# A change to a kernel

A Trainium2 kernel in raw Bass. Each change is traced through the code before it is run; then its result is given, and at the end why.

## The inputs

From the reference program:

~~~python
kernel_name = 'mk_early_fusion_d1_tok_img1024_r4_02913f'
~~~

The reference program's inputs, by name, type and shape:

~~~text
x: float32 [8, 256, 256, 3]
txt: float32 [8, 128, 256]
L0_tok_ccm: float32 [3, 3]
L0_tok_ccm_bias: float32 [3]
L0_tok_shifts: float32 [3, 16]
L0_tok_slopes: float32 [3, 16]
L0_tok_conv_w: float32 [3, 1]
L0_tok_conv_b: float32 [1]
L0_attn_W_DKV: float32 [256, 64]
L0_attn_W_UK: float32 [64, 256]
L0_attn_W_UV: float32 [64, 256]
L0_attn_W_UQ: float32 [256, 256]
L0_attn_W_O: float32 [256, 256]
L0_ffn_router_w: float32 [256, 8]
L0_ffn_w1: float32 [8, 256, 1024]
L0_ffn_w2: float32 [8, 1024, 256]
L0_ffn_bias: float32 [1, 1, 256]
~~~

## The kernel

This version passes the check below. Parts that the changes do not touch are left out, as marked.

~~~python
from contextlib import ExitStack
import numpy as np
import concourse.bass as bass
from concourse import mybir
F32 = mybir.dt.float32
F32R = mybir.dt.float32r
BF16 = mybir.dt.bfloat16
I32 = mybir.dt.int32
U32 = mybir.dt.uint32
ALU = mybir.AluOpType
ACT = mybir.ActivationFunctionType
AX_X = mybir.AxisListType.X
P = 128
B = 8
NT = 3
T = NT * P
DIM = 256
KC = DIM // P
LAT = 64
HEADS = 16
HD = DIM // HEADS
HALF = HEADS // 2
CH = 3
PTS = 16
E = 8
TOPK = 2
FFN = 1024
FC = FFN // P
TILES = B * NT
CAP = TILES * P // E
CT = CAP // P
SLOTS = TOPK * E * CAP
EPS = 1e-5
SCALE = 1.0 / np.sqrt(HD)
MASKED = -1.0e30
Q_PARTS = (0, 0, 0, 1, 1, 2)
K_PARTS = (0, 1, 2, 0, 1, 0)
MROW = len(Q_PARTS) * HD
MPARTS = 2
SROWS = MROW + MPARTS
GH = 4
BANK_TILES = ((0, 2), (1,))
NW = KC * FFN
TOKENS = B * T
OUT_ROWS = TOKENS + P
ROW = DIM + 4
ROUTER_STEPS = 29
RANK_STEP = 14
FAR = float(1 << 20)
NPRM = 9 + 3 + 48 + 48 + 3 + 1 + DIM
MAT_UK = KC * P + KC * DIM
MAT_WO = MAT_UK + 2 * DIM
NMAT = MAT_WO + KC * DIM + KC * E
def rows_to_all(ap, n):
    return bass.AP(tensor=ap.tensor, offset=ap.offset, ap=[[0, P], [1, n]])
def build(nc, x, txt, params, mats, w1, w2, out):
    slot_rows = nc.dram_tensor("slot_rows", [SLOTS, ROW], F32, kind="Internal").ap()
    with ExitStack() as ctx:
        def sb(name, shape, dt=F32, where=None):
            return (where or ctx).enter_context(nc.sbuf_tensor(name, shape, dt))
        banks = [ctx.enter_context(nc.psum_tensor(f"bank{i}", [P, 512], F32)) for i in range(2)]
        s_bank = ctx.enter_context(nc.psum_tensor("s_bank", [P, 3, 512], F32))
        t_bank = ctx.enter_context(nc.psum_tensor("t_bank", [P, 3, 512], F32))
        ident = sb("ident", [P, P])
        wr = [sb(f"wr{i}", [P, NW]) for i in range(2)]
        w_in = [ctx.enter_context(nc.semaphore(f"w_in{i}")) for i in range(2)]
        sent = [ctx.enter_context(nc.semaphore(f"sent{q}")) for q in range(2)]
        sent_last = ctx.enter_context(nc.semaphore("sent_last"))
        res_out = ctx.enter_context(nc.semaphore("res_out"))
        common = (ident, banks, s_bank, t_bank, sb)
        routed = (sent, sent_last, res_out)
        front(nc, common, wr, w_in, routed, x, txt, params, mats, w1, w2, slot_rows, out)
        experts(nc, common, wr, w_in, routed, w1, w2, slot_rows, out)
def front(nc, common, wr, w_in, routed, x, txt, params, mats, w1, w2, slot_rows, out):
    ident, banks, s_bank, t_bank, sb = common
    sent, sent_last, res_out = routed
    IT = NT - 1
    W = DIM
    KE = TOPK * E
    NG = 2
    FIRST, LAST = -1, 2 * B + 4
    def live(b):
        return 0 <= b < B
    def turn_live(n):
        return 0 <= n < 2 * B
    def late(b):
        return 2 <= b < B
    with ExitStack() as own:
        def buf(name, shape, dt=F32):
            return sb(name, shape, dt, own)
        def sem(name):
            return own.enter_context(nc.semaphore(name))
        hid = buf("hid", [P, B, NT, DIM])
# ... lines 94 to 100 left out
        flag_i = buf("flag_i", [1, 1], I32)
        prm = buf("prm", [P, NPRM])
        bias = prm[:, NPRM - DIM:NPRM]
# ... lines 104 to 107 left out
        conv_t = prm[:, 108:111]
        convb_t = prm[:, 111:112]
        curve_w = buf("curve_w", [P, CH * PTS])
        minus_s = buf("minus_s", [P, CH])
        warm = buf("warm", [P, NT])
        less = buf("less", [P, MPARTS * HALF * T // P], BF16)
        mat = buf("mat", [P, NMAT])
        dkv = mat[:, 0:KC * P].rearrange("p (c n) -> p c n", c=KC)
        uq = mat[:, KC * P:KC * P + KC * DIM].rearrange("p (c n) -> p c n", c=KC)
        uk = mat[:, MAT_UK:MAT_UK + DIM]
        uv = mat[:, MAT_UK + DIM:MAT_WO]
        wo = mat[:, MAT_WO:MAT_WO + KC * DIM].rearrange("p (c n) -> p c n", c=KC)
        rw = mat[:, MAT_WO + KC * DIM:NMAT].rearrange("p (c e) -> p c e", c=KC)
        xin = [wr[q][:, 0:CH * IT * W].rearrange("p (c j w) -> p c j w", j=IT, c=CH) for q in range(2)]
        acc = wr[0][:, IT * W * CH:NW].rearrange("p (j w) -> p j w", j=IT)
        g = buf("g", [P, CH, IT, W])
        r = buf("r", [P, CH, IT, W])
        stats = buf("stats", [P, NT, 6])
        mv = buf("mv", [P, NT, 2])
        ve = buf("ve", [P, NT])
        rstd = buf("rstd", [P, NT])
        xn = buf("xn", [P, NT, DIM])
        xnT = buf("xnT", [P, KC, T])
        ckvT = buf("ckvT", [P, T])
        part = [[buf(f"part{k}{i}", [P, T], BF16) for i in range(3)] for k in range(4)]
        qs = [[buf(f"qs{q}{h}", [SROWS, HALF, T], BF16) for h in range(2)] for q in range(2)]
        ks = [[buf(f"ks{q}{h}", [SROWS, HALF, T], BF16) for h in range(2)] for q in range(2)]
        vb = [buf(f"vb{q}", [P, NT, HEADS, 32]) for q in range(2)]
        mx = buf("mx", [P, NG, NT, GH])
        ms = buf("ms", [P, NG, NT, MPARTS, GH], BF16)
        mT = buf("mT", [MPARTS * GH, NG, T], BF16)
        pt = buf("pt", [P, 4, 2, 2 * T])
        cx = buf("cx", [P, NG, T])
        rs = buf("rs", [P, NG, NT, GH])
        cxn = [buf(f"cxn{q}", [P, NT, P]) for q in range(2)]
        cn = buf("cn", [P, KC, T])
        tri = buf("tri", [P, P], BF16)
        ones = buf("ones", [P, P], BF16)
        iota_i = buf("iota_i", [P, TOPK, E], I32)
        base_i = buf("base_i", [P, TOPK, E], I32)
        iota_e = buf("iota_e", [P, TOPK, E])
        base = buf("base", [P, TOPK, E])
        token = buf("token", [P, TILES + 1], I32)
        empty = buf("empty", [P, 1, ROW])
        stats2 = buf("stats2", [P, NT, 6])
        mv2 = buf("mv2", [P, NT, 2])
        ve2 = buf("ve2", [P, NT])
        rstd2 = buf("rstd2", [P, NT])
        row = [buf(f"row{q}", [P, NT, ROW]) for q in range(2)]
        rowT = buf("rowT", [P, KC, T])
        logits = buf("logits", [P, NT, E])
        top = buf("top", [P, NT, 8])
        top_i = buf("top_i", [P, NT, 8], U32)
        top_f = buf("top_f", [P, NT, TOPK])
        shifted = buf("shifted", [P, NT, E])
        expd = buf("expd", [P, NT, E])
        ssum = buf("ssum", [P, NT])
        rsum = buf("rsum", [P, NT])
        etop = buf("etop", [P, NT, TOPK])
        oh = buf("oh", [P, NT, TOPK, E])
        ohb = buf("ohb", [P, NT, KE], BF16)
        seen = buf("seen", [P, NT + 1, KE], BF16)
        pick = buf("pick", [P, NT, TOPK, E])
        ranked = buf("ranked", [P, NT, TOPK, E])
        rank = buf("rank", [P, NT, TOPK])
        first = buf("first", [P, NT, TOPK])
        full = buf("full", [P, NT, TOPK])
        slot_f = buf("slot_f", [P, NT, TOPK])
        slot_i = [buf(f"slot_i{q}", [P, NT, TOPK], I32) for q in range(2)]
        consts = sem("consts")
        masks = sem("masks")
        ones_made = sem("ones_made")
        minus_made = sem("minus_made")
        minus_in = sem("minus_in")
        curve_made = sem("curve_made")
        warm_made = sem("warm_made")
        stack_soft = sem("stack_soft")
        routes_ready = sem("routes_ready")
        prm_in = sem("prm_in")
        mats_in = sem("mats_in")
        rest_in = sem("rest_in")
        text_in = [sem(f"text_in{i}") for i in range(2)]
        x_in = [sem(f"x_in{q}") for q in range(2)]
        empty_made = sem("empty_made")
        zeroed = sem("zeroed")
# ... lines 193 to 255 left out
        PIECES = 4
        def logit_bank(b):
            return C[:, T:T + NT * E] if b < B - 2 else s_bank[:, 0, 0:NT * E]
        def rank_bank(b):
            return C[:, T:T + NT * KE] if b < B - 2 else s_bank[:, 1, 0:NT * KE]
        def project_bank(b, k):
            return s_bank[:, 2, :] if b == B - 1 and k else M[0]
        def rows_bank(b, c):
            return M[1] if b == B - 1 and c else M[0]
        EARLY = 2
        EARLY_ORDER = (((0, 0), (1, 0), (2, 0), (0, 1), (1, 1), (3, 0), (0, 2), (1, 2), (2, 1), (3, 1), (2, 2), (3, 2)),
                       tuple((k, i) for half in ((0, 1), (2, 3)) for i in range(3) for k in half))
        EARLY_BANKS = (("s0", "s1", "s2", "t0"), (1, "C", 1, "C"))
        def bank_of(key):
            if key == "C":
                return C
            return M[key] if key in (0, 1) else (s_bank if key[0] == "s" else t_bank)[:, int(key[1]), :]
        def qk_step(b, k, stage):
            return 12 * b + (EARLY_ORDER[b].index((k, stage)) if b < EARLY else 3 * k + stage) + 1
        def part_made(b, k, stage):
            if b == 0:
                mine = [(kk, i) for kk, i in EARLY_ORDER[0] if kk % 2 == k % 2]
                return (part_dve if k % 2 else part_sb), mine.index((k, stage)) + 1
            return part_sb, qk_step(b, k, stage) - 6
        def part_key(b, k):
            return EARLY_BANKS[b][k] if b < EARLY else 1
        def stack_count(b, half):
            return 16 * (NL * (b + 1) - (len(K_PARTS) if half == 0 else 0))
        def stack(queue, b, k, stage, landed=None):
            half, s = k // 2, k % 2
            dst = (ks if s else qs)[b % 2][half]
            queue.wait_ge(*part_made(b, k, stage))
            if b >= 2 and stage == 0:
                queue.wait_ge(t_ready, 12 * (2 * (b - 2) + half + 1))
            for at, piece in enumerate(K_PARTS if s else Q_PARTS):
                if piece == stage:
                    queue.dma_start(dst[at:MROW:len(Q_PARTS)], part[k][stage][:, :]).then_inc(landed or stack_in[half], 16)
        block = own.enter_context(nc.Block())
        @block.sync
        def _(sp):
            def load_x(b):
                if b >= 2:
                    sp.wait_ge(g_step, 6 * (b - 2) + 6)
                sp.dma_start(xin[b % 2].rearrange("p c j w -> p (c j w)"), x[b]).then_inc(x_in[b % 2], 16)
            def empty_rows(i):
                if i == 0:
                    sp.wait_ge(empty_made, 3)
                    sp.dma_start(out[TOKENS:OUT_ROWS, :], empty[:, 0, 0:DIM]).then_inc(zeroed, 16)
                share = SLOTS // P // PIECES
                flat = slot_rows.rearrange("(a p) d -> p a d", p=P)
                sp.dma_start(flat[:, i * share:(i + 1) * share, :],
                             empty[:, :, :].to_broadcast([P, share, ROW])).then_inc(zeroed, 16)
            def store(b):
                if b < B - 1:
                    sp.wait_ge(res_done, b + 1)
                else:
                    sp.wait_ge(res_last, 1)
                sp.dma_start(out[b * T:(b + 1) * T, :].rearrange("(t p) d -> p t d", p=P),
                             hid[:, b, :, :]).then_inc(res_out, 16)
            load_x(0)
            sp.wait_ge(x_in[0], 16)
            sp.dma_start(mat[:, 0:MAT_WO], mats[:, 0:MAT_WO]).then_inc(mats_in, 16)
            load_x(1)
            sp.dma_start(mat[:, MAT_WO:NMAT], mats[:, MAT_WO:NMAT]).then_inc(rest_in, 16)
            sp.dma_start(hid[:, 1:B, NT - 1, :], txt[1:B].rearrange("b p d -> p b d")).then_inc(text_in[1], 16)
            load_x(2)
            for i in range(3):
                stack(sp, 0, 0, i)
            for i in range(3):
                for k in (2, 3):
                    stack(sp, 0, k, i)
            for n in range(FIRST, LAST):
                b = n // 2
                if n % 2 == 0:
                    if b + 1 == 1:
                        for i in range(3):
                            for k in (2, 3):
                                stack(sp, 1, k, i)
                    elif live(b + 1):
                        for i in range(3):
                            stack(sp, b + 1, 3, i)
                    if live(b + 2) and live(b + 4):
                        load_x(b + 4)
                    if live(b - 2):
                        store(b - 2)
                    if b + 2 == B:
                        sp.wait_ge(tok_done, B)
                        for i, w in enumerate(weight_layouts(w1, w2, 0)):
                            sp.dma_start(wr[i][:, :].rearrange("p (c f) -> p c f", f=w.shape[2]),
                                         w).then_inc(w_in[i], 16)
                else:
                    if b + 2 == 1:
                        for i in range(3):
                            for k in (0, 1):
                                stack(sp, 1, k, i)
                        load_x(3)
                    elif live(b + 2):
                        for k in range(3):
                            for i in range(3):
                                stack(sp, b + 2, k, i)
                if 0 <= n < PIECES:
                    empty_rows(n)
            for i in range(2):
                sp.wait_ge(w_in[i], 16)
            sp.wait_ge(zeroed, 16 * (PIECES + 1))
        @block.gpsimd
        def _(pool):
            pool.memset(ident[:, :], 0.0).then_inc(consts, 1)
            pool.memset(eps_t[:, :], EPS).then_inc(consts, 1)
            pool.memset(neg_half[:, :], -0.5).then_inc(consts, 1)
            pool.wait_ge(consts, 3)
            pool.affine_select(out=ident[:, :], in_=ident[:, :], compare_op=ALU.not_equal, fill=1.0, base=0,
                               pattern=[[-1, P]], channel_multiplier=1).then_inc(consts, 1)
            pool.wait_ge(consts, 4)
            pool.tensor_copy(ident_b[:, :], ident[:, :]).then_inc(consts, 1)
            pool.memset(less[:, :], -1.0).then_inc(minus_made, 1)
            pool.memset(minus_b[:, :], 0.0).then_inc(masks, 1)
            pool.memset(mask_q[:, :], 0.0).then_inc(masks, 1)
            pool.memset(mask_k[:, :], 0.0).then_inc(masks, 1)
            pool.wait_ge(masks, 3)
            pool.affine_select(out=minus_b[:, :], in_=minus_b[:, :], compare_op=ALU.not_equal, fill=-1.0, base=0,
                               pattern=[[-1, P]], channel_multiplier=1).then_inc(masks, 1)
            pool.affine_select(out=mask_q[:, :], in_=mask_q[:, :], compare_op=ALU.is_ge, fill=MASKED, base=0,
                               pattern=[[-1, P]], channel_multiplier=1).then_inc(masks, 1)
            pool.affine_select(out=mask_k[:, :], in_=mask_k[:, :], compare_op=ALU.is_ge, fill=MASKED, base=0,
                               pattern=[[1, P]], channel_multiplier=-1).then_inc(masks, 1)
            pool.wait_ge(prm_in, 16)
            pool.tensor_scalar(minus_s[:, :], shift_t.rearrange("p (c n) -> p c n", c=CH)[:, :, 0], -1.0, None,
                               ALU.mult).then_inc(shifts_made, 1)
            for c in range(CH):
                pool.tensor_scalar(curve_w[:, c * PTS:(c + 1) * PTS], slope_t[:, c * PTS:(c + 1) * PTS],
                                   conv_t[:, c:c + 1], None, ALU.mult).then_inc(curve_made, 1)
            pool.memset(empty[:, :, :], 0.0).then_inc(empty_made, 1)
            pool.iota(token[:, :], pattern=[[P, TILES + 1]], base=0, channel_multiplier=1).then_inc(empty_made, 1)
            pool.wait_ge(empty_made, 2)
            pool.tensor_copy(empty[:, 0, DIM:DIM + 1].bitcast(I32), token[:, TILES:TILES + 1]).then_inc(empty_made, 1)
            pool.wait_ge(empty_made, 3)
            for q in range(2):
                pool.memset(vb[q][:, :, :, HD:2 * HD], 1.0).then_inc(ones_made, 1)
            pool.wait_ge(ones_made, 2)
            def rstds(b):
                pool.wait_ge(var_done, NT * b + NT)
                pool.tensor_tensor(ve[:, :], mv[:, :, 1], eps_t[:, :], ALU.add).then_inc(ve_done, 1)
                pool.wait_ge(ve_done, b + 1)
                pool.tensor_tensor(rstd[:, :], ve[:, :], neg_half[:, :], ALU.pow).then_inc(rstd_done, 1)
            def rstds2(b):
                pool.wait_ge(var2_done, NT * b + NT)
                pool.tensor_tensor(ve2[:, :], mv2[:, :, 1], eps_t[:, :], ALU.add).then_inc(ve2_done, 1)
                pool.wait_ge(ve2_done, b + 1)
                pool.tensor_tensor(rstd2[:, :], ve2[:, :], neg_half[:, :], ALU.pow).then_inc(rstd2_done, 1)
            def residual(b):
                pool.wait_ge(row_done, (NT + 1) * b + NT + 1)
                pool.tensor_tensor(hid[:, b, :, :], hid[:, b, :, :],
                                   bias.rearrange("p (o d) -> p o d", o=1).to_broadcast([P, NT, DIM]),
                                   ALU.add).then_inc(res_done, 1)
            def send(b, i):
                q, (k, t) = b % 2, divmod(i, NT)
                pool.indirect_dma_start(
                    out=slot_rows, out_offset=bass.IndirectOffsetOnAxis(ap=slot_i[q][:, t, k:k + 1], axis=0),
                    in_=row[q][:, t, :], in_offset=None, bounds_check=SLOTS - 1,
                    oob_is_err=False).then_inc(sent_last if b == B - 1 and k else sent[q], 16)
            def paced(n, p):
                if turn_live(n):
                    pool.wait_ge(exp_done, 3 * (4 * n + p) + 1)
            rstds(0)
            pool.memset(tri[:, :], 1.0).then_inc(routes_ready, 1)
            pool.memset(ones[:, :], 1.0).then_inc(routes_ready, 1)
            pool.memset(seen[:, :, :], 0.0).then_inc(routes_ready, 1)
            pool.iota(iota_i[:, :, :], pattern=[[0, TOPK], [1, E]], base=0,
                      channel_multiplier=0).then_inc(routes_ready, 1)
            pool.iota(base_i[:, :, :], pattern=[[E * CAP, TOPK], [CAP, E]], base=0,
                      channel_multiplier=0).then_inc(routes_ready, 1)
            for q in range(2):
                pool.memset(row[q][:, :, DIM + 1 + TOPK:ROW], 0.0).then_inc(routes_ready, 1)
            pool.wait_ge(routes_ready, 7)
            pool.affine_select(out=tri[:, :], in_=tri[:, :], compare_op=ALU.is_gt, fill=0.0, base=0,
                               pattern=[[1, P]], channel_multiplier=-1).then_inc(routes_ready, 1)
            pool.tensor_copy(iota_e[:, :, :], iota_i[:, :, :]).then_inc(routes_ready, 1)
            pool.tensor_copy(base[:, :, :], base_i[:, :, :]).then_inc(routes_ready, 1)
# ... lines 435 to 437 left out
            for n in range(FIRST, LAST):
# ... lines 439 to 450 left out
                else:
                    if live(b - 1):
                        rstds2(b - 1)
                    if b == 2:
                        pool.wait_ge(zeroed, 16 * (PIECES + 1))
# ... lines 456 to 471 left out
        def _(pe):
# ... lines 473 to 558 left out
            def project(b, k):
# ... lines 560 to 562 left out
                for at, t in enumerate((0, 1) if k == 0 else (2,)):
                    for c in range(KC):
                        mm = pe.matmul(dst[:, at * DIM:(at + 1) * DIM], cn[:, c, t * P:(t + 1) * P], wo[:, c, :],
# ... lines 566 to 598 left out
            def token_values(b, i, bank):
                take(bank, v_sb, 2 * b + i + 1)
                for at, t in enumerate((0, 1) if i == 0 else (2,)):
                    mm = pe.matmul(M[bank][:, at * DIM:(at + 1) * DIM], ckvT[:, t * P:(t + 1) * P], uv[:, :],
# ... lines 603 to 612 left out
            def router(b):
# ... lines 614 to 616 left out
                for t in range(NT):
                    for c in range(KC):
                        mm = pe.matmul(dst[:, t * E:(t + 1) * E], rowT[:, c, t * P:(t + 1) * P], rw[:, c, :],
# ... lines 620 to 751 left out
        def _(act):
# ... lines 753 to 821 left out
            def token_values(b, i, bank):
# ... lines 823 to 825 left out
                tiles = slice(0, 2) if i == 0 else slice(2, 3)
                src = M[bank][:, 0:(2 - i) * DIM].rearrange("p (t h d) -> p t h d", h=HEADS, d=HD)
                act.activation(vb[b % 2][:, tiles, :, 0:HD], src, ACT.Copy).then_inc(v_sb, 1)
# ... lines 829 to 930 left out
        def _(dve):
# ... lines 932 to 957 left out
            def normalise(n, grp):
# ... lines 959 to 963 left out
                by = rs[:, grp, :, :].rearrange("p j (h o) -> p j h o", o=1).to_broadcast([P, NT, GH, HD])
                dve.tensor_tensor(dst, src, by, ALU.mult).then_inc(cxn_done, 1)
            def residual(b, k):
                dve.wait_ge(wo_ps, 2 * b + k + 1)
                tiles = slice(0, 2) if k == 0 else slice(2, 3)
                src = project_bank(b, k)[:, 0:(2 - k) * DIM].rearrange("p (t d) -> p t d", d=DIM)
                dve.tensor_tensor(hid[:, b, tiles, :], hid[:, b, tiles, :], src, ALU.add).then_inc(hid_add, 1)
            def colours(b, i):
# ... lines 972 to 976 left out
                dve.scalar_tensor_tensor(out=g[:, d, :, :], in0=xin[b % 2][:, c, :, :],
                                         scalar=ccm_t[:, c * CH + d:c * CH + d + 1], in1=g[:, d, :, :],
                                         op0=ALU.mult, op1=ALU.add).then_inc(g_step, 1)
            def curve(b, channels=range(CH)):
                for c in channels:
                    dve.wait_ge(relu_done, CH * b + c + 1)
                    if c == 0:
                        dve.tensor_scalar(acc, r[:, 0, :, :], curve_w[:, 0:1], convb_t[:, 0:1],
                                          ALU.mult, ALU.add).then_inc(acc_step, 1)
                    else:
                        dve.wait_ge(acc_step, CH * b + c)
                        dve.scalar_tensor_tensor(out=acc, in0=r[:, c, :, :],
                                                 scalar=curve_w[:, c * PTS:c * PTS + 1], in1=acc,
                                                 op0=ALU.mult, op1=ALU.add).then_inc(acc_step, 1)
            def curve_rest(b):
                dve.wait_ge(acc_step, CH * b + CH)
                dve.sem_inc(passed, 1)
                with dve.If(more_points):
                    with dve.Fori(1, PTS) as i:
# ... lines 996 to 999 left out
                        for c in range(CH):
                            dve.wait_ge(more_step, done + CH + c)
                            dve.scalar_tensor_tensor(out=acc, in0=r[:, c, :, :],
                                                     scalar=curve_w[:, bass.ds(c * PTS + i, 1)], in1=acc,
                                                     op0=ALU.mult, op1=ALU.add).then_inc(more_step, 1)
# ... lines 1005 to 1037 left out
            def scaled2(b):
# ... lines 1039 to 1042 left out
                for t in range(NT):
                    dve.tensor_scalar(row[q][:, t, 0:DIM], hid[:, b, t, :], mv2[:, t, 0:1], rstd2[:, t:t + 1],
                                      ALU.subtract, ALU.mult).then_inc(row_done, 1)
                dve.tensor_copy(row[q][:, :, DIM:DIM + 1].bitcast(I32),
                                token[:, NT * b:NT * b + NT].rearrange("p (t o) -> p t o", o=1)).then_inc(row_done, 1)
            def choose(b):
# ... lines 1049 to 1053 left out
                dve.tensor_tensor(shifted[:, :, :], logits[:, :, :], top[:, :, 0:1].to_broadcast([P, NT, E]),
# ... lines 1055 to 1063 left out
            def mark(b):
                dve.wait_ge(step, steps[0])
                then(dve.tensor_copy(top_f[:, :, :], top_i[:, :, 0:TOPK]))
                for c in range(TOPK):
                    then(dve.tensor_tensor(oh[:, :, c, :], iota_e[:, 0:1, :].to_broadcast([P, NT, E]),
                                           top_f[:, :, c:c + 1].to_broadcast([P, NT, E]), ALU.is_equal), c == 1)
                then(dve.tensor_copy(ohb[:, :, :], oh[:, :, :, :].rearrange("p t k e -> p t (k e)")))
                for t in range(NT):
                    ins = dve.tensor_tensor(seen[:, t + 1, :], seen[:, t, :], ohb[:, t, :], ALU.add)
# ... lines 1073 to 1076 left out
            def weigh(b):
                q = b % 2
                dve.wait_ge(gate_exp, b + 1)
                then(dve.tensor_reduce(ssum[:, :], expd[:, :, :], AX_X, ALU.add), False)
# ... lines 1081 to 1083 left out
                then(dve.tensor_reduce(etop[:, :, :], pick[:, :, :, :], AX_X, ALU.add))
                then(dve.tensor_tensor(row[q][:, :, DIM + 1:DIM + 1 + TOPK], etop[:, :, :],
                                       rsum[:, :].rearrange("p (t o) -> p t o", o=1).to_broadcast([P, NT, TOPK]),
                                       ALU.mult), False)
                for t in range(NT):
                    then(dve.tensor_tensor(pick[:, t, :, :], base[:, :, :], oh[:, t, :, :], ALU.mult), t == NT - 1)
                then(dve.tensor_reduce(first[:, :, :], pick[:, :, :, :], AX_X, ALU.add), False)
                dve.wait_ge(rank_ps, b + 1)
                then(dve.tensor_copy(seen[:, 0, :], seen[:, NT, :]), False)
            def place(b):
                q = b % 2
                then(dve.tensor_reduce(rank[:, :, :], ranked[:, :, :, :], AX_X, ALU.add))
                then(dve.tensor_scalar(full[:, :, :], rank[:, :, :], float(CAP), FAR, ALU.is_ge, ALU.mult), False)
                then(dve.tensor_tensor(slot_f[:, :, :], rank[:, :, :], first[:, :, :], ALU.add))
                then(dve.tensor_tensor(slot_f[:, :, :], slot_f[:, :, :], full[:, :, :], ALU.add))
# ... lines 1099 to 1108 left out
            def last_residual(b):
                dve.wait_ge(row_done, (NT + 1) * b + NT + 1)
                dve.tensor_tensor(hid[:, b, :, :], hid[:, b, :, :],
                                  bias.rearrange("p (o d) -> p o d", o=1).to_broadcast([P, NT, DIM]),
                                  ALU.add).then_inc(res_last, 1)
# ... lines 1114 to 1214 left out
    return bank[:, i, T:T + P], w
def pair_region(bank, j):
    w = (j + 1) * P
    if j == 2:
        return bank[:, 0:2, 0:w]
    if j == 1:
        return bank[:, 2, :].rearrange("p (i c) -> p i c", i=2)
    return bank[:, 0:2, T:T + P]
def weight_layouts(w1, w2, e):
    return w1[e].rearrange("(c p) f -> p c f", p=P), w2[e].rearrange("(c p) d -> p c d", p=P)
def experts(nc, common, wr, w_in, routed, w1, w2, slot_rows, out):
    ident, banks, s_bank, t_bank, sb = common
    sent, sent_last, res_out = routed
    U = TOPK * E
    NX = 4
    with ExitStack() as own:
        def buf(name, shape, dt=F32):
            return sb(name, shape, dt, own)
        def sem(name):
            return own.enter_context(nc.semaphore(name))
        wh = [[buf(f"wh{i}{q}", [P, NW], F32R) for q in range(2)] for i in range(2)]
        wl = [[buf(f"wl{i}{q}", [P, NW], F32R) for q in range(2)] for i in range(2)]
        xr = [buf(f"xr{i}", [P, CT, ROW]) for i in range(NX)]
        xh = [buf(f"xh{k}", [P, KC, CAP], F32R) for k in range(TOPK)]
        xl = [buf(f"xl{k}", [P, KC, CAP], F32R) for k in range(TOPK)]
        h = [buf(f"h{i}", [P, CAP]) for i in range(2)]
        hh = buf("hh", [P, FC, CAP], F32R)
        hl = buf("hl", [P, FC, CAP], F32R)
        yo = [buf(f"yo{k}", [P, CT, DIM]) for k in range(TOPK)]
        w_split = [sem(f"w_split{i}") for i in range(2)]
        w_first = [sem(f"w_first{i}") for i in range(2)]
        x_in = [sem(f"e_x_in{i}") for i in range(NX)]
        x_ps = sem("x_ps")
        xh_done = sem("xh_done")
        xl_done = sem("xl_done")
        w_high = [sem(f"w_high{i}") for i in range(2)]
        h_ps = sem("h_ps")
        gelu_done = sem("gelu_done")
        hl_done = sem("hl_done")
        y_ps = sem("y_ps")
        y_sb = sem("y_sb")
        added = sem("added")
        h_banks = [t_bank[:, 0, 0:CAP], t_bank[:, 1, 0:CAP], t_bank[:, 2, 0:CAP]]
        NH = len(h_banks)
        x_banks = s_bank[:, 0:KC, 0:CAP]
        y_banks = [banks[0][:, 0:DIM], banks[1][:, 0:DIM], s_bank[:, KC, 0:DIM]]
        ROWS_AT = 4
        PIECE = 256
        PIECES = [slice(at, at + PIECE) for at in range(0, NW, PIECE)]
        def steps(u):
            return FC * u
        def last_in_bank(u, f):
            if f >= NH:
                return steps(u) + f - NH
            return steps(u - 1) + max(g for g in range(FC) if g % NH == f % NH)
        block = own.enter_context(nc.Block())
        def rows_of(dram, u):
            return dram.rearrange("(s t p) d -> s p t d", t=CT, p=P)[(u % TOPK) * E + u // TOPK]
        @block.sync
        def _(sp):
            def load_rows(u):
                sp.dma_start(xr[u % NX][:, :, :], rows_of(slot_rows, u)).then_inc(x_in[u % NX], 16)
            def load_weights(e, i):
                w = weight_layouts(w1, w2, e)[i]
                sp.wait_ge(w_split[i], 2 * e)
                sp.dma_start(wr[i][:, :].rearrange("p (c f) -> p c f", f=w.shape[2]), w).then_inc(w_in[i], 16)
            sp.wait_ge(sent[0], 16 * (B // 2) * NT * TOPK)
            sp.wait_ge(sent[1], 16 * ((B // 2) * NT * TOPK - NT))
            load_rows(0)
            sp.wait_ge(sent_last, 16 * NT)
            for u in range(1, NX):
                load_rows(u)
            for i in range(2):
                load_weights(1, i)
            for u in range(U):
                i, e = u % 2, u // 2 + 2
                if e < E:
                    load_weights(e, i)
                if u + NX < U:
                    sp.wait_ge(added, 16 * CT * (u + 1))
                    load_rows(u + NX)
        @block.gpsimd
        def _(pool):
            def split(e, i):
                q = e % 2
                pool.wait_ge(w_in[i], 16 * (e + 1))
                if e >= 2:
                    if i == 0:
                        pool.wait_ge(h_ps, steps(TOPK * (e - 1)))
                    else:
                        pool.wait_ge(y_ps, CT * TOPK * (e - 1))
                for cols in PIECES:
                    pool.tensor_copy(wh[i][q][:, cols], wr[i][:, cols]).then_inc(w_high[i], 1)
                pool.wait_ge(w_high[i], len(PIECES) * e)
                for cols in PIECES:
                    m = pool.tensor_tensor(wl[i][q][:, cols], wr[i][:, cols], wh[i][q][:, cols].bitcast(F32),
# ... lines 1311 to 1322 stand in the diff
                        in_=yo[u % TOPK][:, t, :], in_offset=None, bounds_check=OUT_ROWS - 1,
                        compute_op=ALU.add).then_inc(added, 16)
            pool.wait_ge(w_first[1], 2)
            pool.tensor_tensor(wl[1][0][:, :], wr[1][:, :], wh[1][0][:, :].bitcast(F32),
                               ALU.subtract).then_inc(w_split[1], 2)
            split(1, 0)
            split(1, 1)
            for u in range(U):
                if u:
                    add_rows(u - 1)
                e = (u + 3) // 2
                if u and e < E:
                    split(e, 1 - u % 2)
            add_rows(U - 1)
            pool.wait_ge(added, 16 * CT * U)
        @block.scalar
        def _(act):
            def rows(u):
                act.wait_ge(x_ps, u + 1)
                if u >= 2:
                    act.wait_ge(h_ps, steps(u - 1))
                act.activation(xh[u % TOPK][:, :, :], x_banks, ACT.Copy).then_inc(xh_done, 1)
            def hidden(u, f):
                at = steps(u) + f
                act.wait_ge(h_ps, at + 1)
                act.activation(hh[:, f, :], h_banks[f % NH], ACT.Gelu_apprx_tanh)
                if at >= 2:
                    act.wait_ge(hl_done, at - 1)
                act.activation(h[f % 2][:, :], h_banks[f % NH], ACT.Gelu_apprx_tanh).then_inc(gelu_done, 1)
            def results(u):
                k = u % TOPK
                if u >= TOPK:
                    act.wait_ge(added, 16 * CT * (u - 1))
                for t in range(CT):
                    act.wait_ge(y_ps, CT * u + t + 1)
                    act.activation(yo[k][:, t, :], y_banks[t], ACT.Copy,
                                   scale=xr[u % NX][:, t, DIM + 1 + k:DIM + 2 + k]).then_inc(y_sb, 1)
            def first_high(i):
                act.wait_ge(w_in[i], 16)
                for half in range(2):
                    cols = slice(half * NW // 2, (half + 1) * NW // 2)
                    act.activation(wh[i][0][:, cols], wr[i][:, cols], ACT.Copy).then_inc(w_first[i], 1)
            first_high(0)
            rows(0)
            first_high(1)
            rows(1)
            for f in range(FC):
                hidden(0, f)
            for u in range(U):
                for f in range(FC):
                    if u + 1 < U and f < FC - 1:
                        hidden(u + 1, f)
                    if u + 2 < U and f == ROWS_AT:
                        rows(u + 2)
                results(u)
                if u + 1 < U:
                    hidden(u + 1, FC - 1)
        @block.vector
        def _(dve):
            def rows(u):
                dve.wait_ge(xh_done, u + 1)
                dve.tensor_tensor(xl[u % TOPK][:, :, :], x_banks, xh[u % TOPK][:, :, :].bitcast(F32),
                                  ALU.subtract).then_inc(xl_done, 1)
            def hidden(u, f):
                at = steps(u) + f
                dve.wait_ge(gelu_done, at + 1)
                dve.tensor_tensor(hl[:, f, :], h[f % 2][:, :], hh[:, f, :].bitcast(F32),
                                  ALU.subtract).then_inc(hl_done, 1)
            for half in range(2):
                cols = slice(half * NW // 2, (half + 1) * NW // 2)
                dve.wait_ge(w_first[0], half + 1)
                dve.tensor_tensor(wl[0][0][:, cols], wr[0][:, cols], wh[0][0][:, cols].bitcast(F32),
                                  ALU.subtract).then_inc(w_split[0], 1)
            rows(0)
            rows(1)
            for f in range(FC):
                hidden(0, f)
            for u in range(U):
                for f in range(FC):
                    if u + 1 < U:
                        hidden(u + 1, f)
                    if u + 2 < U and f == ROWS_AT:
                        rows(u + 2)
        @block.tensor
        def _(pe):
            def transpose_rows(u):
                rows = xr[u % NX]
                pe.wait_ge(x_in[u % NX], 16 * (u // NX + 1))
                if u:
                    pe.wait_ge(xl_done, u)
                for t in range(CT):
                    for c in range(KC):
                        m = pe.transpose(s_bank[:, c, t * P:(t + 1) * P], rows[:, t, c * P:(c + 1) * P], ident[:, :])
                m.then_inc(x_ps, 1)
            def hidden(u, f):
                q, k = (u // TOPK) % 2, u % TOPK
                w1h, w1l = (w[0][q][:, :].rearrange("p (c f) -> p c f", c=KC) for w in (wh, wl))
                cols = slice(f * P, (f + 1) * P)
                if f == 0:
                    pe.wait_ge(xl_done, u + 1)
                    pe.wait_ge(w_split[0], 2 * (u // TOPK) + 2)
                if last_in_bank(u, f) >= 0:
                    pe.wait_ge(gelu_done, last_in_bank(u, f) + 1)
                parts = [(w, xx, c) for c in range(KC) for w, xx in ((w1h, xh[k]), (w1h, xl[k]), (w1l, xh[k]))]
                for i, (w, xx, c) in enumerate(parts):
# ... lines 1428 to 1440 stand in the diff
                    for i, (hx, w) in enumerate(((hh, w2h), (hh, w2l), (hl, w2h))):
                        m = pe.matmul(y_banks[t], hx[:, f, rows], w[:, f, :], start=(f == 0 and i == 0),
                                      stop=(f == FC - 1 and i == 2))
                    if f == FC - 1:
                        m.then_inc(y_ps, 1)
            transpose_rows(0)
# ... lines 1447 to 1459 stand in the diff
        a = np.asarray(a)
        rows = KC * P
        wide = np.zeros((rows, cols or a.shape[1]), a.dtype)
        wide[:a.shape[0], :a.shape[1]] = a
        return wide.reshape(KC, P, -1).transpose(1, 0, 2).reshape(P, -1)
    def of(name):
        return np.asarray(inputs[f"L0_{name}"])
    x = np.asarray(inputs["x"]).reshape(B, NT - 1, P, DIM, CH).transpose(0, 2, 4, 1, 3).reshape(B, P, -1)
    params = np.concatenate([of(f"tok_{n}").ravel() for n in _TOK] + [of("ffn_bias").ravel()])
    def by_depth(a):
        return a.reshape(-1, 2, HALF, HD).transpose(0, 1, 3, 2).reshape(-1, DIM)
    up = np.zeros((P, 2 * DIM), x.dtype)
    up[:LAT] = np.concatenate([by_depth(of("attn_W_UK")), of("attn_W_UV")], axis=1)
    mats = np.concatenate([by_rows(of("attn_W_DKV"), P), by_rows(by_depth(of("attn_W_UQ"))), up, by_rows(of("attn_W_O")),
                           by_rows(of("ffn_router_w"))], axis=1)
    return {"x": x, "txt": inputs["txt"], "params": params, "mats": mats, "w1": of("ffn_w1"), "w2": of("ffn_w2")}
def kernel(**inputs):
    import concourse.bacc as _bacc
    from concourse.bass_utils import run_bass_kernel_spmd as _run
    nc = _bacc.Bacc("TRN2", target_bir_lowering=False, num_devices=1)
    arrays, args = {}, []
    for name, data in laid_out(inputs).items():
        a = np.ascontiguousarray(data)
        arrays[f"in_{name}"] = a
        args.append(nc.dram_tensor(f"in_{name}", a.shape, mybir.dt.from_np(a.dtype), kind="ExternalInput").ap())
    out = nc.dram_tensor("out", (OUT_ROWS, DIM), F32, kind="ExternalOutput").ap()
    build(nc, *args, out)
    return _run(nc, [arrays], core_ids=[0]).results[0]["out"][:TOKENS].reshape(B, T, DIM)
~~~

## The check

Each version is built for the chip and then run in the instruction-level simulator with its race detector on. The run must end, and the outputs must be finite and agree with the reference within bounds. A version can fail by a data race, a semaphore race, a deadlock, NaN or inf, wrong values, a read of memory that it has not written, or a refusal by the build. The simulator fills memory that was never written with NaN and refuses most reads of bytes that still belong to an earlier tile.

## Change 1, to the kernel above

~~~diff
--- before.py
+++ after.py
@@ -1311,12 +1311,12 @@
                                            ALU.subtract)
                 m.then_inc(w_split[i], 2)
             def add_rows(u):
-                pool.wait_ge(y_sb, CT * (u + 1))
-                if u:
-                    pool.wait_ge(added, 16 * CT * u)
+                if u >= TOPK:
+                    pool.wait_ge(added, 16 * CT * TOPK * (u // TOPK))
                 else:
                     pool.wait_ge(res_out, 16 * B)
                 for t in range(CT):
+                    pool.wait_ge(y_sb, CT * u + t + 1)
                     pool.indirect_dma_start(
                         out=out, out_offset=bass.IndirectOffsetOnAxis(
                             ap=xr[u % NX][:, t, DIM:DIM + 1].bitcast(I32), axis=0),
@@ -1428,13 +1428,13 @@
                     m = pe.matmul(h_banks[f % NH], w[:, c, cols], xx[:, c, :], start=(i == 0),
                                   stop=(i == len(parts) - 1))
                 m.then_inc(h_ps, 1)
-            def result(u, f):
+            def result(u, f, tiles=range(CT)):
                 q = (u // TOPK) % 2
                 w2h, w2l = (w[1][q][:, :].rearrange("p (c d) -> p c d", c=FC) for w in (wh, wl))
                 if f == 0:
                     pe.wait_ge(w_split[1], 2 * (u // TOPK) + 2)
                 pe.wait_ge(hl_done, steps(u) + f + 1)
-                for t in range(CT):
+                for t in tiles:
                     rows = slice(t * P, (t + 1) * P)
                     if f == 0 and u:
                         pe.wait_ge(y_sb, CT * (u - 1) + t + 1)
@@ -1447,13 +1447,15 @@
             transpose_rows(1)
             for f in range(FC):
                 hidden(0, f)
-            for u in range(U):
+            for u in range(U - 1):
                 for f in range(FC):
                     result(u, f)
-                    if u + 1 < U:
-                        hidden(u + 1, f)
+                    hidden(u + 1, f)
                     if u + 2 < U and f == ROWS_AT:
                         transpose_rows(u + 2)
+            for t in range(CT):
+                for f in range(FC):
+                    result(U - 1, f, (t,))
 _TOK = ("ccm", "ccm_bias", "shifts", "slopes", "conv_w", "conv_b")
 def laid_out(inputs):
     def by_rows(a, cols=None):
~~~

### Trace

1. Diff, hunk by hunk.
 - `add_rows` (gpsimd): the wait `added >= 16*CT*u` for every u >= 1 becomes `16*CT*TOPK*(u // TOPK)` for u >= 2. Units 0 and 1 both wait on `res_out`. The wait on `y_sb` moves into the tile loop as `CT*u + t + 1`. Touched: `added`, `res_out`, `y_sb`, `yo`, `xr`, `out`.
 - `result` (tensor): a new argument `tiles`, default `range(CT)`.
 - Main PE loop: runs to U-1. Unit 15's results run tile by tile with f inside. Touched: `y_banks`, `hh`, `hl`, `y_ps`.

2. Constants: TILES = 24, CAP = 24*128/8 = 384, CT = 3, U = 16, FC = 8, NX = 4. Each unit issues 3 accumulating DMAs, worth 48 on `added`; all units give 768.

3. The last PE block, u = 15. For t = 0, f = 0 the waits are `w_split[1] >= 16`, `hl_done >= 121` and `y_sb >= 3*14+0+1 = 43`. f = 7 needs `hl_done >= 128`. Does anything on ACT wait for PE here? At loop u = 14, ACT runs `hidden(15, 0..6)`, then `results(14)`, then `hidden(15, 7)`. `results(14)` needs `y_ps` up to 45, which PE gave at f = 7 of unit 14, before `hidden(15, 7)` on PE. Unit 14's `y_sb` and the last GELU then follow, so no cycle appears.

4. Accumulation in that block. `start=(f == 0 and i == 0)` falls once per tile, on `banks[0]`, `banks[1]` and `s_bank[:, 2]`, three different banks. While ACT drains tile 0, PE writes tile 1 in another bank. Each tile increments `y_ps` at f = 7, giving 46, 47, 48, which are the values of `CT*15 + t + 1`. The Trainium skill says matmuls complete in program order, so one increment on the last matmul covers its tile. `hh` and `hl` for unit 15 have no later writer, so repeated reads over t are safe.

5. The moved `y_sb` wait. For u = 0 the values are 1, 2, 3; for u = 7, 22, 23, 24; for u = 15, 46, 47, 48. `results` increments once per tile in order on ACT, so each DMA starts after its own `yo[k][:, t, :]` is written. That is closed by `.then_inc(y_sb, 1)` on the activation.

6. The widened window. Values of the new wait: u = 0 and 1, none on `added` (only `res_out >= 128`); u = 2 and 3, 96; u = 4 and 5, 192; u = 14 and 15, 672. So units 2e and 2e+1 are in flight together, while pairs remain separated by a full total. Can both add to the same row of `out`? Unit 2e holds expert e's first-choice rows, and 2e+1 its second-choice rows (`(u % TOPK) * E + u // TOPK`). A token's two top entries are different experts, so real token rows are disjoint. Unused slots carry `token[:, TILES]`, which is 3072+p, with zero row and zero gate; these dump rows can coincide, but they add zero and lie outside `[:TOKENS]`. Values are not harmed there. Whether the checker minds such dump-row overlap is not shown by the printed lines; tiles of one unit could also overlap there before the change.

7. Who else waits on `added`? Three places, none edited:
 - ACT `results(u)`: for u >= 2, `added >= 16*CT*(u-1)`, guarding the reuse of `yo[u % 2]`.
 - SP: `added >= 16*CT*(u+1)` before `load_rows(u + NX)`, guarding `xr[u % NX]`.
 - Pool at the end: 768, the full total, safe.

8. ACT at u = 2 waits for 48, meaning unit 0 complete. Before the change unit 1 could not issue until `added >= 48`, so the first 48 counts were unit 0's alone. Now unit 1's three DMAs may be in flight with unit 0's, and up to 96 counts are available. Can 48 be met with, for example, 40 counts from unit 0 and 8 from unit 1? The Trainium skill says each of the 16 engines posts its own +1, and that two DMAs in flight on one semaphore let the later one's early completions fill the earlier one's count. It also states that DMAs on one queue are not ordered by that queue.

9. Does some other chain order unit 1's issue after unit 0's completion? On Pool between them stands `split(2, 0)`, with waits `w_in[0] >= 48` and `h_ps >= steps(2) = 16`. SP issues `load_weights(2, 0)` at its u = 0 before its own `added` wait, so no order comes from there. `results(1)` on ACT has u < TOPK, so it has no `added` wait, and its `y_sb` 4..6 depend only on `y_ps`. PE's `hidden(1, ·)` and `result(1, ·)` depend on `xl_done`, `hl_done`, `w_split` and `y_sb`, none of which follows `added`. `res_out` precedes both units. So nothing orders them except elapsed time.

10. The same at SP, u = 0: `added >= 48`, then `load_rows(4)` overwrites `xr[0]`, whose column `DIM` holds unit 0's destination indices. A middle trip: `results(4)` and SP u = 2 wait for 144, while units 2 and 3 (counts 97 to 192) are both in flight. Late trips: `results(14)` waits for 48*13 = 624, inside the pair 12 and 13. SP's last such wait is u = 10, at 528. Odd units wait for even multiples of 48, which are full totals: `results(3)` waits for 96, and unit 2 itself cannot issue before 96. So exactly the even-u waits became ambiguous.

11. Consequence for data: a premature 48 would let ACT overwrite `yo[0]` while unit 0's DMAs still read it. A unit of PE work probably separates the pair in time, so wrong numbers are unlikely in a given run. The ambiguity itself is structural, however. Unedited code avoids the same shape: `send` puts the last batch's second choices on `sent_last`, so the wait on `sent[1]` is for that semaphore's complete total.

12. Forecast. Deadlock, PSUM order and real output rows close. The first fault met should be the waits on `added` at odd multiples of 48, which increments of two unordered units can satisfy: a semaphore race, present on every schedule as a missing order. Reported as a data race on `yo` or `xr`, it would be the same cause seen from the memory side, which ranks second. Dump-row overlap ranks third.

Verdict before the run: it fails with a semaphore race (chance of passing: 13 in 100).

### Result

The version failed with a semaphore race.

~~~text
SemaphoreRace: Pool (I-8112) increments semaphore 201:added from 48 to 64 and is not ordered after SP (I-7991)'s wait for it >= 48, which can be met by Pool (I-8080) (incremented it to 16), Pool (I-8084) (incremented it to 32), Pool (I-8088) (incremented it to 48) and also by Pool (I-8084) (incremented it to 32), Pool (I-8088) (incremented it to 48) and this update: on hardware the wait may pass after either.
~~~

## Trying a fix

Step 10 found it: I-7991 is SP's wait at u = 0; I-8080, I-8084 and I-8088 are unit 0's three DMAs, and I-8112 is unit 1's first. Each unit of a pair needs its own count, so that pairs still overlap.

~~~diff
--- before.py
+++ after.py
@@ -1254,5 +1254,5 @@
         y_ps = sem("y_ps")
         y_sb = sem("y_sb")
-        added = sem("added")
+        added = [sem(f"added{k}") for k in range(TOPK)]
         h_banks = [t_bank[:, 0, 0:CAP], t_bank[:, 1, 0:CAP], t_bank[:, 2, 0:CAP]]
         NH = len(h_banks)
@@ -1292,5 +1292,5 @@
                     load_weights(e, i)
                 if u + NX < U:
-                    sp.wait_ge(added, 16 * CT * (u + 1))
+                    sp.wait_ge(added[u % TOPK], 16 * CT * (u // TOPK + 1))
                     load_rows(u + NX)
         @block.gpsimd
@@ -1313,5 +1313,6 @@
             def add_rows(u):
                 if u >= TOPK:
-                    pool.wait_ge(added, 16 * CT * TOPK * (u // TOPK))
+                    for k in range(TOPK):
+                        pool.wait_ge(added[k], 16 * CT * (u // TOPK))
                 else:
                     pool.wait_ge(res_out, 16 * B)
@@ -1322,5 +1323,5 @@
                             ap=xr[u % NX][:, t, DIM:DIM + 1].bitcast(I32), axis=0),
                         in_=yo[u % TOPK][:, t, :], in_offset=None, bounds_check=OUT_ROWS - 1,
-                        compute_op=ALU.add).then_inc(added, 16)
+                        compute_op=ALU.add).then_inc(added[u % TOPK], 16)
             pool.wait_ge(w_first[1], 2)
             pool.tensor_tensor(wl[1][0][:, :], wr[1][:, :], wh[1][0][:, :].bitcast(F32),
@@ -1335,5 +1336,6 @@
                     split(e, 1 - u % 2)
             add_rows(U - 1)
-            pool.wait_ge(added, 16 * CT * U)
+            for k in range(TOPK):
+                pool.wait_ge(added[k], 16 * CT * E)
         @block.scalar
         def _(act):
@@ -1353,5 +1355,5 @@
                 k = u % TOPK
                 if u >= TOPK:
-                    act.wait_ge(added, 16 * CT * (u - 1))
+                    act.wait_ge(added[k], 16 * CT * (u // TOPK))
                 for t in range(CT):
                     act.wait_ge(y_ps, CT * u + t + 1)
~~~

Every wait now names one parity's full total. Unit u + 2 increments the same semaphore only after Pool has waited for unit u's total, so no uncounted increment can fill SP's or ACT's wait. Each semaphore ends at 16 * 3 * 8 = 384, and one semaphore more is needed. The main risk is a data race on dump rows that both units of a pair add to, which the first message may have hidden. Chance of passing: 77 in 100.

The patched version failed with a data race.

~~~text
RaceCondition: Single-core race (core 0)
READ(out) without proper synchronization with prior op WRITE(out) that updates added0 to 240, but this READ only waited on added0 >= 192. Both are SDMA packets (numbered per (queue, engine) ring, over the whole run, in the order their producers registered them): prior is packet #80 on SWDGE queue 0 (qPoolDynamic) engine 10; current is packet #83 on SWDGE queue 0 (qPoolDynamic) engine 10: same ring (engine 10), but no packet from #80 up to (not including) #83 carries DMB, and a bit on the later packet itself orders nothing before it. Remedy: DMB on the earlier packet (or one between them) if th [cut]
[cut]
~~~

### A second try, on top of the first

The semaphore race is gone; the dump-row overlap that step 12 ranked third now shows. The message is cut, but its numbers place both accesses. Units 0, 2, 4 and 6 bring added0 to 4 * 48 = 192, so 240 is unit 8's third DMA. Packet #83 comes three after #80; at one packet per DMA on that ring, it is unit 9's third, whose Pool wait is added0 >= 192. The real rows of units 8 and 9 are disjoint, so the shared row is likely 3072 + p, carried by unused slots of both. The change removed the wait between them. Pairs can stay in flight if unused slots write nothing. Bounding the scatter at TOKENS - 1 and skipping beyond, as `send` skips overflow, also covers tiles of one unit.

~~~diff
--- before.py
+++ after.py
@@ -1322,5 +1322,5 @@
                         out=out, out_offset=bass.IndirectOffsetOnAxis(
                             ap=xr[u % NX][:, t, DIM:DIM + 1].bitcast(I32), axis=0),
-                        in_=yo[u % TOPK][:, t, :], in_offset=None, bounds_check=OUT_ROWS - 1,
+                        in_=yo[u % TOPK][:, t, :], in_offset=None, bounds_check=TOKENS - 1, oob_is_err=False,
                         compute_op=ALU.add).then_inc(added[u % TOPK], 16)
             pool.wait_ge(w_first[1], 2)
~~~

Indices from 3072 upwards are skipped, so only real tokens are added, and a token's two experts differ: the units of a pair touch no common row. The skipped rows held zeros and lie outside the returned slice. `send` already counts full totals on DMAs that skip rows, so the waits should hold. The remaining risk is a skipped row combined with accumulation, or an overlap that was not on a dump row. Chance of passing: 84 in 100.

The patched version passed the check.

The run confirms the two patches together: per-parity totals on `added[k]`, and a scatter that skips indices from 3072 upwards; the first was also run alone and met the data race, the second was not run without the first, and the patched version was not run on a chip. Both faults are cured, and the units of a pair can still overlap. If `oob_is_err` is true by default, which the printed lines do not show, what is given up is the report of a stray index past `OUT_ROWS - 1`; such an index is now skipped. That units 8 and 9 met on a dump row fits the pass, which prints no index.

## Why change 1 failed

Two rules decide the case, both from the Trainium skill's DMA page. When DMAs in flight share a semaphore, a later one's increments can fill an earlier one's count. An accumulating DMA reads its destination and writes it later, so another access to the same bytes has to wait for its semaphore. Within one ring a later packet's read is not ordered after an earlier packet's write.

Before the change, `pool.wait_ge(added, 16 * CT * u)` served both rules: each unit's scatters waited for all earlier units. With that wait gone inside a pair, splitting the semaphore restores the counts but leaves the two units' accumulations unordered. Inside a pair, real token rows need no order, since a token's two experts differ. Unused slots share the rows from 3072 upwards, so those additions have to be ordered, separated or, as here, skipped.

A chip is exposed to the first fault too: the same page reports stale data from such sharing of a semaphore. No run here shows it on a chip.

The trace in hindsight. The forecast was right about the first fault, and its third-ranked doubt became the second. Steps 8 to 10 decided the semaphore race: the wait for 48, the absence of an order between units 0 and 1, and SP's u = 0 wait before `load_rows(4)`. Step 9's list leaves out `gelu_done`, which `hidden(1, ·)` on PE also waits for, but for unit 1 that does not follow `added` either. The counts in steps 6 and 10 hold: 144 at u = 4, 624 for `results(14)`, 528 for SP's u = 10, 672 for unit 14. Step 11's remark that wrong numbers are "unlikely in a given run" is a guess about time. Step 6 left open whether the checker minds dump-row overlap. The data race and the pass after the scatter's bound was lowered point to yes: additions of zero leave the values alone, yet they are still unordered accesses. The patched version skips those rows, for tiles of one unit as well as for paired units.

To carry over. When a change lets a second group of DMAs issue before the first completes, recheck every unedited wait on their shared semaphore: a threshold below the total that can be in flight no longer tells which group finished. Then recheck every row that both groups can write, padding rows included: separate semaphores mend the counts, not the overlap.
